# Gated linear attention with decay combined with a top-4 mixture of experts

A Trainium2 kernel in Tile, and a series of changes to it. Each change is traced through the code, then its result is given.

The kernel normalises eight sequences of 512 tokens, routes each token to four of 16 experts, and stores the normalised rows with their expert weights in `xn_d`. `sort` and `table` turn the routing into at most 143 blocks of 128 slots, each block belonging to one expert; the block loop gathers rows with `gather`, runs `gate_up` and `down` against the resident `wexp`, and writes `y_d`. Attention runs per sequence in chunks of 128 tokens, with Tensor matmuls into eight PSUM banks under the tags `a`, `k`, `m` and `d`, while Scalar and Vector evacuate them. `mixture` and `last` gather the four expert rows of each token and combine them with the shared expert, the attention projection and `x`. Tile generates the semaphores and slot waits; `on_pe` and `behind` add order on one engine in the order of tracing.

## The inputs

The reference program's inputs, by name, type and shape:

~~~text
L0_attn_x: float32 [8, 512, 512]
L0_attn_Wq: float32 [512, 512]
L0_attn_Wk: float32 [512, 512]
L0_attn_Wv: float32 [512, 512]
L0_attn_Wo: float32 [512, 512]
L0_attn_Wg1: float32 [512, 32]
L0_attn_Wg2: float32 [32, 512]
L0_attn_norm_weight: float32 [512]
L0_ffn_gate_w: float32 [16, 512]
L0_ffn_Wg: float32 [16, 512, 128]
L0_ffn_Wu: float32 [16, 512, 128]
L0_ffn_Wd: float32 [16, 128, 512]
L0_ffn_sWg: float32 [512, 128]
L0_ffn_sWu: float32 [512, 128]
L0_ffn_sWd: float32 [128, 512]
L0_ffn_shared_gate_w: float32 [512, 1]
~~~

## The kernel

This version passes the check below.

~~~python
from contextlib import ExitStack, contextmanager, nullcontext
import numpy as np
import concourse.bass as bass
import concourse.tile as tile
from concourse import mybir
from concourse._compat import with_exitstack
from concourse.ap import dram_disjoint_views
F32 = mybir.dt.float32
F16 = mybir.dt.float16
I32 = mybir.dt.int32
U32 = mybir.dt.uint32
AF = mybir.ActivationFunctionType
ALU = mybir.AluOpType
AX = mybir.AxisListType
P = 128
B, N, D = 8, 512, 512
H, HD = 16, 32
G, HG = 4, 4
C = 128
NC = N // C
NT = B * NC
KC = D // P
E, F, TOPK = 16, 128, 4
EA = E + 1
RK = HD
Q = 32
LN_EPS, RMS_EPS = 1e-5, 1e-6
BASE = 10000.0
NB = (B * N * TOPK + E * (P - 1)) // P
WE = KC * 2 * F + D
TMP = 4
FIRST = 2
NBQ = -(-NB // 4)
QUAD = 4
GROUP = 16
SWAP = [(i + HD // 2) % HD for i in range(HD)]
def shape_constants():
    f = np.float32
    c = {}
    lam = -(f(2.0) ** (f(-8.0) * (np.arange(H, dtype=f) + f(1.0)) / f(H))).astype(f)
    i = np.arange(C, dtype=f)
    diff = i[None, :] - i[:, None]
    dec = np.exp(lam[None, :, None] * np.maximum(diff, f(0.0))[:, None, :])
    c["dmask"] = np.where(diff[:, None, :] >= 0, dec, f(0.0))
    dq = np.exp(lam[:, None] * (i[None, :] + f(1.0)))
    c["dq"] = np.repeat(dq.reshape(G, HG, 1, C), HD, axis=2).reshape(G, P, C).transpose(1, 0, 2)
    c["dk"] = np.exp(lam[None, :] * (f(C) - f(1.0) - i[:, None]))
    lc = np.exp(lam * f(C))
    c["lamc"] = np.repeat(lc.reshape(G, HG, 1), HD, axis=2).reshape(G, P).T
    half = HD // 2
    theta = (f(BASE) ** (f(-2.0) * np.arange(half, dtype=f) / f(HD))).astype(f)
    ang = (np.arange(N, dtype=f)[None, :] * theta[:, None]).astype(f)
    c["cos"] = np.tile(np.cos(ang), (2 * HG, 1))
    c["sin"] = np.tile(np.concatenate([-np.sin(ang), np.sin(ang)], axis=0), (HG, 1))
    c["ident"] = np.eye(P)
    sel = np.zeros((P, H - HG + Q))
    exp = np.zeros((H, G, P))
    for g in range(G):
        for j in range(HG):
            sel[j * HD : (j + 1) * HD, H - HG + j] = 1.0 / HD
            exp[g * HG + j, g, j * HD : (j + 1) * HD] = 1.0
    c["sel"] = sel
    c["four"] = np.tile(np.eye(Q), (P // Q, P // Q))
    c["fold"] = np.tile(np.eye(Q)[:, :EA], (P // Q, 1))
    c["tri"] = np.triu(np.ones((P, P)), 1)
    c["iota_e"] = np.tile(np.arange(E), (P, 1))
    c["reset"] = np.tile((np.arange(NT) > 0)[None], (P, E)).reshape(P, E * NT)
    out = {k: np.ascontiguousarray(v.reshape(P, -1), dtype=f) for k, v in c.items()}
    out["exp"] = exp.reshape(H, D).astype(f)
    out["iota_b"] = (np.arange(P, dtype=f)[:, None] // Q * NBQ + np.arange(NBQ, dtype=f)).astype(f)
    out["whole"] = np.tile(np.arange(NB), (P, 1)).astype(np.float16)
    out["token"] = (
        np.arange(NT)[None, :] * P + np.arange(P)[:, None] - B * N // 2).astype(np.float16)
    return out
@with_exitstack
def tile_block(ctx: ExitStack, tc: tile.TileContext, a: dict, out: bass.AP):
    nc = tc.nc
    PSUM = bass.MemoryType.PSUM
    x = a["x"]
    dram = ctx.enter_context(tc.tile_pool(name="dram", bufs=1, space=bass.MemoryType.DRAM))
    const = ctx.enter_context(tc.tile_pool(name="const", bufs=1))
    pp = ctx.enter_context(tc.tile_pool(name="pp", bufs=1, space=PSUM))
    def bank(tag, name):
        return pp.tile([P, 512], F32, tag=tag, name=name, bufs={"a": 4, "k": 1, "m": 1, "d": 2}[tag])
    xn_d = dram.tile([B * N, D + E], F32, name="xn_d", tag="xn_d")
    xT_d = [dram.tile([P, KC * N], F32, name=f"xT_d{b}", tag=f"xT_d{b}") for b in range(B)]
    sh_d = [dram.tile([N, D], F32, name=f"sh_d{b}", tag=f"sh_d{b}") for b in range(B)]
    s_d = [dram.tile([N, D], F32, name=f"s_d{b}", tag=f"s_d{b}") for b in range(FIRST)]
    y_d = dram.tile([NB * P, D], F32, name="y_d", tag="y_d")
    def load(pool, name, shape, dt=F32):
        t = pool.tile(shape, dt, tag=name, name=name, bufs=1)
        flat = t if len(shape) == 2 else t.rearrange(
            "p a b -> p (a b)" if len(shape) == 3 else "p a b c -> p (a b c)")
        nc.sync.dma_start(flat, a[name])
        return t
    def load_w(pool, name):
        t = pool.tile([P, KC, D], F32, tag=name, name=name, bufs=1)
        nc.sync.dma_start(t, a[name].rearrange("(k p) n -> p k n", p=P))
        return t
    root = const.tile([P, 1], F32, tag="root", name="root")
    nc.vector.memset(root, -0.5)
    eps_rms = const.tile([P, 1], F32, tag="eps_rms", name="eps_rms")
    nc.vector.memset(eps_rms, RMS_EPS)
    left = ExitStack()
    right = ExitStack()
    ctx.enter_context(left)
    ctx.enter_context(right)
    att = ctx.enter_context(tc.tile_pool(name="att", bufs=1, side="left"))
    scr1 = left.enter_context(tc.tile_pool(name="scr1", bufs=1, side="left"))
    p1 = right.enter_context(tc.tile_pool(name="p1", bufs=1, side="right"))
    xs_of = {}
    def load_x(b):
        t = p1.tile([P, NC, D], F32, tag="x", name=f"x_{b}", bufs=3)
        rows = x[b].rearrange("(t p) d -> p t d", p=P)
        for ts in [slice(i, i + 1) for i in range(NC)] if b == 0 else [slice(0, NC)]:
            nc.sync.dma_start(t[:, ts, :], rows[:, ts, :])
        xs_of[b] = t
    load_x(0)
    ident = load(const, "ident", [P, P])
    rt_w = load(p1, "rt_w", [P, KC, Q])
    fold = load(p1, "fold", [P, EA])
    load_x(1)
    sw = p1.tile([P, WE], F32, tag="sw", name="sw", bufs=1)
    nc.sync.dma_start(sw, a["experts"][:, E, :])
    iota_e = load(p1, "iota_e", [P, E])
    tri = load(p1, "tri", [P, P])
    reset = load(p1, "reset", [P, E * NT])
    token = load(const, "token", [P, NT], F16)
    whole = load(const, "whole", [P, NB], F16)
    iota_b = load(p1, "iota_b", [P, NBQ])
    ones = p1.tile([P, P], F32, tag="ones", name="ones")
    nc.vector.memset(ones, 1.0)
    load_x(2)
    wv = load_w(const, "wv")
    wg1 = load(const, "wg1", [P, KC, Q])
    wg2 = load(const, "wg2", [P, P])
    four = load(const, "four", [P, P])
    wge = load(const, "wge", [P, D])
    wk = load_w(const, "wk")
    cos = load(const, "cos", [P, N])
    sin = load(const, "sin", [P, N])
    wq = load_w(const, "wq")
    dk = load(const, "dk", [P, H])
    lamc = load(const, "lamc", [P, G])
    dq = load(const, "dq", [P, G, C])
    dmask = load(const, "dmask", [P, H, C])
    sel = load(const, "sel", [P, H - HG + Q])
    nw = load(const, "nw", [P, G])
    wo = load_w(const, "wo")
    w4 = p1.tile([P, NT, TOPK], F32, tag="w4", name="w4")
    posi = const.tile([P, TOPK, NT], I32, tag="posi", name="posi")
    sp = const.tile([P, 2, TOPK * NT], F16, tag="slot", name="sp")
    eoff = const.tile([P, 2, NBQ], I32, tag="eoff", name="eoff")
    def of_block(what, i):
        return eoff[i // NBQ * Q : i // NBQ * Q + 1, what, i % NBQ : i % NBQ + 1]
    idx = p1.tile([P, TOPK, NT], F32, tag="idx", name="idx")
    last_pe = []
    @contextmanager
    def on_pe():
        with tc.issue_after(last_pe[-1]) if last_pe else nullcontext():
            yield
        traced = nc.cur_bb.bb.instructions
        last_pe.append(next(
            i for i in reversed(traced) if i.engine == mybir.EngineType.PE))
    def behind(engine):
        last = next(
            (i for i in reversed(nc.cur_bb.bb.instructions) if i.engine == engine), None)
        return tc.issue_after(last) if last else nullcontext()
    POOL, DVE, ACT = (
        mybir.EngineType.Pool, mybir.EngineType.DVE, mybir.EngineType.Activation)
    xT_of, xT1_of, plT_of, lg_of, h1_of, sg_of = ({} for _ in range(6))
    oh = p1.tile([P, TOPK, E, NT], F32, tag="oh", name="oh")
    mask = p1.tile([P, E, NT], F32, tag="mask", name="mask")
    def norm(b):
        xs = xs_of[b]
        mv = p1.tile([P, NC, 2], F32, tag="mv", name=f"mv_{b}", bufs=2)
        rstd = p1.tile([P, NC], F32, tag="rstd", name=f"rstd_{b}", bufs=2)
        tiles = [slice(t, t + 1) for t in range(NC)] if b == 0 else [slice(0, NC)]
        def stand(engine):
            return behind(engine) if b < 2 else nullcontext()
        def center(ts):
            for t in range(ts.start, ts.stop):
                with stand(DVE):
                    nc.vector.tensor_scalar(
                        xs[:, t, :], xs[:, t, :], mv[:, t, 0:1], rstd[:, t : t + 1],
                        ALU.subtract, ALU.mult)
        for i, ts in enumerate(tiles):
            for t in range(ts.start, ts.stop):
                st = p1.tile([P, 6], F32, tag="st", name=f"st_{b}_{t}", bufs=4)
                with stand(DVE):
                    nc.vector.bn_stats(st, xs[:, t, :])
                with stand(DVE):
                    nc.vector.bn_aggr(mv[:, t, :], st)
            with stand(POOL):
                nc.gpsimd.tensor_scalar(rstd[:, ts], mv[:, ts, 1], LN_EPS, None, ALU.add)
            with stand(POOL):
                nc.gpsimd.tensor_tensor(
                    rstd[:, ts], rstd[:, ts],
                    root.to_broadcast([P, ts.stop - ts.start]), ALU.pow)
            if i:
                center(tiles[i - 1])
        center(tiles[-1])
        nc.sync.dma_start(
            xn_d[b * N : (b + 1) * N, :D].rearrange("(t p) d -> p t d", p=P), xs)
    def turn(b):
        xs = xs_of.pop(b)
        if b:
            xT = p1.tile([P, KC, N], F32, tag="xT1", name=f"xT1_{b}", bufs=2)
        else:
            xT = xT_of[b] = att.tile([P, KC, N], F32, tag="xT", name=f"xT_{b}", bufs=1)
        xT1_of[b] = xT
        for t in range(NC):
            ps = bank("a", f"psT_{b}_{t}")
            with on_pe():
                for k in range(KC):
                    nc.tensor.transpose(
                        ps[:, k * P : (k + 1) * P], xs[:, t, k * P : (k + 1) * P], ident)
            nc.scalar.copy(
                xT[:, :, t * P : (t + 1) * P], ps.rearrange("p (k n) -> p k n", n=P))
        if b:
            nc.sync.dma_start(xT_d[b], xT.rearrange("p k n -> p (k n)"))
    def route_1(b):
        plT = bank("a", f"plT_{b}")
        with on_pe():
            for k in range(KC):
                nc.tensor.matmul(
                    plT[k * Q : (k + 1) * Q, :], lhsT=rt_w[:, k, :], rhs=xT1_of[b][:, k, :],
                    start=True, stop=True)
        lT = p1.tile([P, N], F32, tag="lT", name=f"lT_{b}", bufs=1)
        nc.vector.tensor_copy(lT, plT)
        plT_of[b] = lT
    def route_2(b):
        lT = plT_of.pop(b)
        pl = bank("a", f"pl_{b}")
        with on_pe():
            for t in range(NC):
                nc.tensor.matmul(
                    pl[:, t * EA : (t + 1) * EA], lhsT=lT[:, t * P : (t + 1) * P], rhs=fold,
                    start=True, stop=True)
        lg = p1.tile([P, NC, EA], F32, tag="lg", name=f"lg_{b}", bufs=2)
        nc.vector.tensor_copy(lg.rearrange("p t e -> p (t e)"), pl[:, : NC * EA])
        sg = p1.tile([P, NC], F32, tag="sg", name=f"sg_{b}", bufs=2)
        nc.scalar.activation(sg, lg[:, :, E], AF.Sigmoid)
        sg_of[b] = sg
        mx = p1.tile([P, NC, 8], F32, tag="mx", name=f"mx_{b}", bufs=2)
        ix = p1.tile([P, NC, 8], U32, tag="ix", name=f"ix_{b}", bufs=2)
        for t in range(NC):
            nc.vector.max(mx[:, t, :], lg[:, t, :E])
            nc.vector.max_index(ix[:, t, :], mx[:, t, :], lg[:, t, :E])
        bt = slice(b * NC, (b + 1) * NC)
        nc.vector.tensor_copy(
            idx[:, :, bt].rearrange("p r t -> p t r"), ix[:, :, :TOPK])
        e4 = p1.tile([P, NC, TOPK], F32, tag="e4", name=f"e4_{b}", bufs=2)
        nc.vector.tensor_tensor(
            e4, mx[:, :, :TOPK], mx[:, :, 0:1].to_broadcast([P, NC, TOPK]), ALU.subtract)
        nc.scalar.activation(e4, e4, AF.Exp)
        den = p1.tile([P, NC], F32, tag="den", name=f"den_{b}", bufs=2)
        nc.vector.tensor_reduce(den, e4, axis=AX.X, op=ALU.add)
        nc.vector.reciprocal(den, den)
        nc.vector.tensor_tensor(
            w4[:, bt, :], e4, den.unsqueeze(2).to_broadcast([P, NC, TOPK]), ALU.mult)
        for q in range(TOPK):
            nc.vector.tensor_tensor(
                oh[:, q, :, bt], idx[:, q, bt].unsqueeze(1).to_broadcast([P, E, NC]),
                iota_e.unsqueeze(2).to_broadcast([P, E, NC]), ALU.is_equal)
        for q in range(1, TOPK):
            nc.vector.tensor_tensor(
                mask[:, :, bt], mask[:, :, bt] if q > 1 else oh[:, 0, :, bt], oh[:, q, :, bt],
                ALU.add)
    def share_1(b):
        pg = bank("m", f"pg_{b}")
        pu = bank("d", f"pu_{b}")
        for ps, o in ((pg, 0), (pu, F)):
            with on_pe():
                for k in range(KC):
                    nc.tensor.matmul(
                        ps, lhsT=sw[:, k * 2 * F + o : k * 2 * F + o + F],
                        rhs=xT1_of[b][:, k, :], start=(k == 0), stop=(k == KC - 1))
        sl = p1.tile([P, N], F32, tag="sl", name=f"sl_{b}", bufs=2)
        nc.scalar.activation(sl, pg, AF.Silu)
        h = p1.tile([P, N], F32, tag="h1", name=f"h1_{b}", bufs=2)
        nc.vector.tensor_tensor(h, sl, pu, ALU.mult)
        h1_of[b] = h
    def share_2(b):
        h, sg = h1_of.pop(b), sg_of.pop(b)
        xT1_of.pop(b)
        sh = p1.tile([P, NC, D], F32, tag="sh1", name=f"sh1_{b}", bufs=2)
        for t in range(NC):
            py = bank("dmaa"[t], f"pys_{b}_{t}")
            with on_pe():
                nc.tensor.matmul(
                    py, lhsT=h[:, t * P : (t + 1) * P], rhs=sw[:, KC * 2 * F :],
                    start=True, stop=True)
            if t % 2:
                nc.vector.tensor_scalar(sh[:, t, :], py, sg[:, t : t + 1], None, ALU.mult)
            else:
                nc.scalar.activation(sh[:, t, :], py, AF.Copy, scale=sg[:, t : t + 1])
        nc.sync.dma_start(sh_d[b].rearrange("(t p) d -> p t d", p=P), sh)
    def sort():
        wt = p1.tile([P, NT, E], F32, tag="h1", name="wt", bufs=2)
        wr = p1.tile([P, NT, E], F32, tag="sl", name="wr", bufs=2)
        for r in range(TOPK):
            nc.gpsimd.tensor_tensor(
                wr if r else wt, oh[:, r].rearrange("p e t -> p t e"),
                w4[:, :, r : r + 1].to_broadcast([P, NT, E]), ALU.mult)
            if r:
                nc.gpsimd.tensor_tensor(wt, wt, wr, ALU.add)
        nc.sync.dma_start(xn_d[:, D:].rearrange("(t p) e -> p t e", p=P), wt)
        mf = mask.rearrange("p e t -> p (e t)")
        total = p1.tile([P, E * NT], F32, tag="lT", name="total", bufs=1)
        at = p1.tile([P, E, NT], F32, tag="at", name="at")
        af = at.rearrange("p e t -> p (e t)")
        for to, by, name in ((total, ones, "total"), (af, tri, "before")):
            ps = bank("a", f"p{name}")
            with on_pe():
                nc.tensor.matmul(ps, lhsT=by, rhs=mf, start=True, stop=True)
            nc.scalar.copy(to, ps)
        yield
        incl = p1.tile([P, E, NT], F32, tag="incl", name="incl")
        fl = incl.rearrange("p e t -> p (e t)")
        with behind(DVE):
            nc.vector.tensor_tensor_scan(fl, reset, total, 0.0, ALU.mult, ALU.add)
        ci = p1.tile([P, E], I32, tag="ci", name="ci")
        with behind(DVE):
            nc.vector.tensor_scalar(ci, incl[:, :, NT - 1], float(P - 1), None, ALU.add)
        with behind(DVE):
            nc.vector.tensor_scalar(ci, ci, 7, None, ALU.logical_shift_right)
        nb = p1.tile([P, E], F32, tag="nb", name="nb")
        with behind(DVE):
            nc.vector.tensor_copy(nb, ci)
        end = p1.tile([P, E], F32, tag="end", name="end")
        with behind(DVE):
            nc.vector.tensor_tensor_scan(end, ones[:, :E], nb, 0.0, ALU.mult, ALU.add)
        with behind(DVE):
            nc.vector.tensor_tensor(nb, end, nb, ALU.subtract)
        with behind(DVE):
            nc.vector.tensor_scalar(nb, nb, float(P), None, ALU.mult)
        yield
        with behind(DVE):
            nc.vector.tensor_tensor(fl, fl, total, ALU.subtract)
        with behind(DVE):
            nc.vector.tensor_tensor(af, af, fl, ALU.add)
        with behind(DVE):
            nc.vector.tensor_tensor(at, at, nb.unsqueeze(2).to_broadcast([P, E, NT]), ALU.add)
        yield
        oa = p1.tile([P, TOPK, E, NT], F32, tag="x", name="oa", bufs=3)
        pos = p1.tile([P, TOPK, NT], F32, tag="pos", name="pos")
        bl = p1.tile([P, 2, TOPK, NT], I32, tag="bl", name="bl")
        for r in range(TOPK):
            with behind(DVE):
                nc.vector.tensor_tensor(oa[:, r], oh[:, r], at, ALU.mult)
            with behind(DVE):
                nc.vector.tensor_reduce(
                    pos[:, r], oa[:, r].rearrange("p e t -> p t e"), axis=AX.X, op=ALU.add)
            with behind(DVE):
                nc.vector.tensor_copy(posi[:, r], pos[:, r])
            with behind(DVE):
                nc.vector.tensor_scalar(bl[:, 0, r], posi[:, r], P - 1, None, ALU.bitwise_and)
            with behind(DVE):
                nc.vector.tensor_scalar(bl[:, 1, r], posi[:, r], 7, None, ALU.logical_shift_right)
            with behind(DVE):
                nc.vector.tensor_copy(
                    sp.rearrange("p w (r t) -> p w r t", t=NT)[:, :, r], bl[:, :, r])
            yield
        cm = p1.tile([P, NBQ, E], F32, tag="xT1", name="cm", bufs=2)
        with behind(DVE):
            nc.vector.tensor_tensor(
                cm, end.unsqueeze(1).to_broadcast([P, NBQ, E]),
                iota_b.unsqueeze(2).to_broadcast([P, NBQ, E]), ALU.is_le)
        ef = p1.tile([P, NBQ], F32, tag="ef", name="ef")
        with behind(DVE):
            nc.vector.tensor_reduce(ef, cm, axis=AX.X, op=ALU.add)
        with behind(DVE):
            nc.vector.tensor_scalar(eoff[:, 0], ef, float(E - 1), float(WE), ALU.min, ALU.mult)
        with behind(DVE):
            nc.vector.tensor_scalar(eoff[:, 1], ef, float(E - 1), float(D), ALU.min, ALU.add)
        yield
    def table(room):
        acc = room[:, :NB]
        free = [2 * NB + 2]
        half = room.bitcast(F16)
        quads = GROUP // QUAD
        def part(*shape):
            n = int(np.prod(shape))
            free[0] += n
            flat = half[:, free[0] - n : free[0]]
            return flat.rearrange("p (q j) -> p q j", j=QUAD) if len(shape) == 2 else (
                flat.rearrange("p (u q j) -> p u q j", u=quads, j=QUAD))
        count = part(NB, QUAD)
        nc.scalar.copy(count, whole.unsqueeze(2).to_broadcast([P, NB, QUAD]))
        homes = [(part(quads, P, QUAD), part(quads, NB, QUAD)) for _ in range(2)]
        def rows(of, n):
            return of.rearrange("p (u j) -> p u j", j=QUAD).unsqueeze(2).to_broadcast(
                [P, of.shape[-1] // QUAD, n, QUAD])
        def make(i):
            place, block = homes[i // GROUP % 2]
            for u in range(0, quads, 2):
                us = slice(u, u + 2)
                lists = slice(i + u * QUAD, i + (u + 2) * QUAD)
                first = lists.start % NT
                def counts(n):
                    return count[:, :n].unsqueeze(1).to_broadcast([P, 2, n, QUAD])
                nc.vector.tensor_tensor(
                    place[:, us], counts(P), rows(sp[:, 0, lists], P), ALU.is_equal)
                nc.vector.tensor_tensor(
                    place[:, us], place[:, us], rows(token[:, first : first + 2 * QUAD], P),
                    ALU.mult)
                nc.vector.tensor_tensor(
                    block[:, us], counts(NB), rows(sp[:, 1, lists], NB), ALU.is_equal)
        make(0)
        yield
        for i in range(0, TOPK * NT, GROUP):
            if i + GROUP < TOPK * NT:
                make(i + GROUP)
            yield
            place, block = homes[i // GROUP % 2]
            pn = bank("a", f"pn_{i}")
            for some in ((0, 5), (5, 10), (10, GROUP)):
                with on_pe():
                    for j in range(*some):
                        nc.tensor.matmul(
                            pn[:, :NB], lhsT=place[:, j // QUAD, :, j % QUAD],
                            rhs=block[:, j // QUAD, :, j % QUAD], start=(j == 0),
                            stop=(j == GROUP - 1))
                if some[1] == GROUP:
                    if i:
                        nc.vector.tensor_tensor(acc, acc, pn[:, :NB], ALU.add)
                    else:
                        nc.vector.tensor_copy(acc, pn[:, :NB])
                yield
        t = const.tile([P, NB], I32, tag="slot", name="slot")
        nc.vector.tensor_scalar(t, acc, float(B * N // 2), None, ALU.add)
        slots.append(t)
    other = []
    def home(b):
        return other[0] if other and (b - FIRST) % 2 else att
    def load_xT(b):
        xT = home(b).tile([P, KC, N], F32, tag="xT", name=f"xT_{b}", bufs=1)
        nc.sync.dma_start(xT.rearrange("p k n -> p (k n)"), xT_d[b])
        xT_of[b] = xT
    slots = []
    scr = [scr1]
    v_of, on_of, kT_of, qT_of, qd_of, sc_of, st_of, g1_of, rs_of, kd_of = ({} for _ in range(10))
    between = [lambda: None]
    def value(b, t):
        if t == 0:
            v_of[b] = att.tile([P, NC, D], F32, tag="v", name=f"v_{b}", bufs=2)
        pv = bank("d" if t % 2 else "m", f"pv_{b}_{t}")
        for k in range(KC):
            with on_pe():
                nc.tensor.matmul(
                    pv, lhsT=xT_of[b][:, k, t * P : (t + 1) * P], rhs=wv[:, k, :],
                    start=(k == 0), stop=(k == KC - 1))
            between[0]()
        nc.scalar.copy(v_of[b][:, t, :], pv)
    def gate_1(b):
        pg1 = bank("a", f"pg1_{b}")
        with on_pe():
            for k in range(KC):
                nc.tensor.matmul(
                    pg1[k * Q : (k + 1) * Q, :], lhsT=wg1[:, k, :], rhs=xT_of[b][:, k, :],
                    start=True, stop=True)
        g1_of[b] = att.tile([P, N], F32, tag="tmp", name=f"g1_{b}", bufs=TMP)
        nc.vector.tensor_copy(g1_of[b], pg1)
    def gate_2(b):
        pf = bank("a", f"pf_{b}")
        with on_pe():
            nc.tensor.matmul(pf, lhsT=four, rhs=g1_of[b], start=True, stop=True)
        g1_of[b] = att.tile([P, N], F32, tag="tmp", name=f"g2_{b}", bufs=TMP)
        nc.vector.tensor_copy(g1_of[b], pf)
    def gate_3(b):
        on_of[b] = home(b).tile([P, G, N], F32, tag="on", name=f"on_{b}", bufs=1)
        g1 = g1_of.pop(b)
        p2s = [bank("a", f"p2_{b}_{g}") for g in range(G)]
        with on_pe():
            for g in range(G):
                gq = slice(g * Q, (g + 1) * Q)
                nc.tensor.matmul(
                    p2s[g], lhsT=wg2[gq, :], rhs=g1[gq, :], start=True, stop=True)
        for g in range(G):
            nc.scalar.activation(on_of[b][:, g, :], p2s[g], AF.Sigmoid)
    def rotated(b, g, n, w):
        ps = bank("m" if n == "k" else "d", f"p{n}_{b}_{g}")
        for k in range(KC):
            with on_pe():
                nc.tensor.matmul(
                    ps, lhsT=w[:, k, g * P : (g + 1) * P], rhs=xT_of[b][:, k, :],
                    start=(k == 0), stop=(k == KC - 1))
            between[0]()
        s = att.tile([P, N], F32, tag="tmp", name=f"s{n}_{b}_{g}", bufs=TMP)
        nc.scalar.activation(s, ps, AF.Silu)
        w_ = att.tile([P, N], F32, tag="tmp", name=f"sw{n}_{b}_{g}", bufs=TMP)
        nc.vector.stream_shuffle(w_, s, SWAP)
        r = att.tile([P, N], F32, tag=f"{n}T", name=f"{n}T_{b}_{g}", bufs=2)
        nc.vector.tensor_tensor(r, s, cos, ALU.mult)
        nc.vector.tensor_tensor(w_, w_, sin, ALU.mult)
        nc.vector.tensor_tensor(r, r, w_, ALU.add)
        return r
    def key(b, g):
        kT_of[g] = rotated(b, g, "k", wk)
    def query(b, g):
        qT_of[g] = rotated(b, g, "q", wq)
    def by_token(b, g):
        pk = bank("k", f"pk_{b}_{g}")
        with on_pe():
            for c in range(NC - 1):
                nc.tensor.transpose(
                    pk[:, c * P : (c + 1) * P], kT_of[g][:, c * C : (c + 1) * C], ident)
        kd = scr[0].tile([P, NC - 1, HG, HD], F32, tag="kd", name=f"kd_{b}_{g}")
        nc.vector.tensor_tensor(
            kd, pk[:, : (NC - 1) * P].rearrange("p (c h d) -> p c h d", c=NC - 1, d=HD),
            dk[:, g * HG : (g + 1) * HG].unsqueeze(1).unsqueeze(3).to_broadcast(
                [P, NC - 1, HG, HD]), ALU.mult)
        kd_of[g] = pk[:, (NC - 1) * P :], kd
    def scores(b, g):
        pkv, kd = kd_of.pop(g)
        with on_pe():
            for c in range(NC - 1):
                for j in range(HG):
                    h = g * HG + j
                    nc.tensor.matmul(
                        pkv[j * HD : (j + 1) * HD, c * HD : (c + 1) * HD], lhsT=kd[:, c, j, :],
                        rhs=v_of[b][:, c, h * HD : (h + 1) * HD], start=True, stop=True)
        kT, qT = kT_of.pop(g), qT_of.pop(g)
        sc_of[g] = []
        pss = [bank("a", f"ps_{b}_{g}_{j}") for j in range(HG)]
        with on_pe():
            for c in range(NC):
                cs = slice(c * C, (c + 1) * C)
                for j in range(HG):
                    hs = slice(j * HD, (j + 1) * HD)
                    nc.tensor.matmul(
                        pss[j][:, cs], lhsT=kT[hs, cs], rhs=qT[hs, cs], start=True, stop=True)
        st = scr[0].tile([P, NC - 1, HD], F32, tag="state", name=f"state_{b}_{g}")
        nc.vector.tensor_copy(st[:, 0], pkv[:, :HD])
        for c in range(1, NC - 1):
            nc.vector.scalar_tensor_tensor(
                st[:, c], st[:, c - 1], lamc[:, g : g + 1], pkv[:, c * HD : (c + 1) * HD],
                ALU.mult, ALU.add)
        st_of[g] = st
        qd = scr[0].tile([P, NC - 1, C], F32, tag="qd", name=f"qd_{b}_{g}")
        nc.vector.tensor_tensor(
            qd, qT[:, C:].rearrange("p (c t) -> p c t", t=C),
            dq[:, g].unsqueeze(1).to_broadcast([P, NC - 1, C]), ALU.mult)
        qd_of[g] = qd
        for j in range(HG):
            s = scr[0].tile([P, NC, C], F32, tag="sc", name=f"sc_{b}_{g}_{j}", bufs=4)
            nc.vector.tensor_tensor(
                s, pss[j].rearrange("p (c t) -> p c t", t=C),
                dmask[:, g * HG + j].unsqueeze(1).to_broadcast([P, NC, C]), ALU.mult)
            sc_of[g].append(s)
    def output(b, g):
        po = bank("d", f"po_{b}_{g}")
        st, qd, sc = st_of.pop(g), qd_of.pop(g), sc_of.pop(g)
        with on_pe():
            for c in range(1, NC):
                for j in range(HG):
                    hs = slice(j * HD, (j + 1) * HD)
                    nc.tensor.matmul(
                        po[hs, c * C : (c + 1) * C], lhsT=st[hs, c - 1, :], rhs=qd[hs, c - 1, :],
                        start=(c == 1), stop=False)
            for c in range(NC):
                for j in range(HG):
                    h = g * HG + j
                    nc.tensor.matmul(
                        po[j * HD : (j + 1) * HD, c * C : (c + 1) * C],
                        lhsT=v_of[b][:, c, h * HD : (h + 1) * HD],
                        rhs=sc[j][:, c], start=False, stop=(c == NC - 1))
        nc.vector.tensor_tensor(on_of[b][:, g, :], po, on_of[b][:, g, :], ALU.mult)
    def squares(b):
        pr = bank("a", f"pr_{b}")
        for g in range(G):
            sq = scr[0].tile([P, N], F32, tag="sc", name=f"sq_{b}_{g}", bufs=4)
            nc.scalar.activation(sq, on_of[b][:, g, :], AF.Square)
            with on_pe():
                for c in range(NC):
                    nc.tensor.matmul(
                        pr[c * Q : (c + 1) * Q, :C], lhsT=sel[:, H - HG - g * HG :][:, :Q],
                        rhs=sq[:, c * C : (c + 1) * C], start=(g == 0), stop=(g == G - 1))
        rs = att.tile([P, C], F32, tag="tmp", name=f"rs_{b}", bufs=TMP)
        nc.scalar.activation(rs, pr[:, :C], AF.Sqrt, bias=eps_rms, scale=1.0)
        nc.vector.reciprocal(rs, rs)
        rs_of[b] = rs
    def normed(b):
        pbs = [bank("a", f"pb_{b}_{c}") for c in range(NC)]
        rs = rs_of.pop(b)
        with on_pe():
            for g in range(G):
                for c in range(NC):
                    cq = slice(c * Q, c * Q + H)
                    nc.tensor.matmul(
                        pbs[c][:, g * C : (g + 1) * C], lhsT=wge[cq, g * P : (g + 1) * P],
                        rhs=rs[cq, :], start=True, stop=True)
        for c in range(NC):
            oc = on_of[b][:, :, c * C : (c + 1) * C]
            nc.vector.tensor_tensor(
                oc, oc, pbs[c].rearrange("p (g t) -> p g t", t=C), ALU.mult)
    def project(b, t):
        pw = bank("d", f"pw_{b}_{t}")
        with on_pe():
            for g in range(G):
                nc.tensor.matmul(
                    pw, lhsT=on_of[b][:, g, t * P : (t + 1) * P], rhs=wo[:, g, :],
                    start=(g == 0), stop=(g == G - 1))
        return pw
    def enter(b, step=lambda: None):
        key(b, 0)
        step()
        query(b, 0)
        step()
        key(b, 1)
        step()
        by_token(b, 0)
        query(b, 1)
        step()
    def sequence(b, step, projected, before=None, defer=False, also=lambda: None):
        n = b + 1
        def project_tiles(q, ts):
            if q is not None:
                for t in ts:
                    projected(q, t, project(q, t))
        fill = ([0], [1], [2], [3], [], [], [], [])
        for g in range(G):
            scores(b, g)
            step()
            if g + 2 < G:
                key(b, g + 2)
            else:
                value(n, 2 * (g - 2))
            if g == 0 and b not in on_of:
                gate_3(b)
            if g + 1 < G:
                by_token(b, g + 1)
            project_tiles(before, fill[2 * g])
            step()
            if g + 2 < G:
                query(b, g + 2)
                if g + 3 == G and n not in xT_of:
                    load_xT(n)
            elif defer:
                (gate_1, gate_2)[g - 2](n)
            if g + 2 == G:
                value(n, 1)
            project_tiles(before, fill[2 * g + 1])
            if fill[2 * g + 1] == [NC - 1]:
                on_of.pop(before, None)
            output(b, g)
            step()
        v_of.pop(b)
        if n == FIRST:
            gate_1(n)
            squares(b)
            value(n, 3)
            normed(b)
            gate_2(n)
            return
        if defer:
            gate_3(n)
        value(n, 3)
        also()
        squares(b)
        step()
        key(n, 0)
        also()
        query(n, 0)
        normed(b)
        also()
        step()
        key(n, 1)
        by_token(n, 0)
        query(n, 1)
        also()
        if not defer:
            for gate, half in ((gate_1, [0, 1]), (gate_2, [2, 3])):
                gate(n)
                project_tiles(b, half)
                also()
            on_of.pop(b)
        step()
    def last_sequence(b, step, projected, before):
        pbs_of, sums = {}, []
        def squares_of(g):
            sq = scr[0].tile([P, N], F32, tag="sq", name=f"sq_{b}_{g}", bufs=2)
            nc.scalar.activation(sq, on_of[b][:, g, :], AF.Square)
            pr = bank("k" if g + 1 == G else "a", f"pr_{b}_{g}")
            with on_pe():
                for c in range(NC):
                    nc.tensor.matmul(
                        pr[c * Q : (c + 1) * Q, :C], lhsT=sel[:, H - HG - g * HG :][:, :Q],
                        rhs=sq[:, c * C : (c + 1) * C], start=True, stop=True)
            rs = att.tile([P, C], F32, tag="tmp", name=f"rs_{b}_{g}", bufs=TMP)
            nc.scalar.activation(rs, pr[:, :C], AF.Sqrt, bias=eps_rms, scale=1.0)
            nc.vector.reciprocal(rs, rs)
            rs_of[g] = rs
        def normed_of(g):
            rs = rs_of.pop(g)
            pbs = [bank(tag, f"pb_{b}_{g}_{c}")
                   for c, tag in enumerate("mddk" if g + 1 == G else "aaaa")]
            with on_pe():
                for c in range(NC):
                    cq = slice(c * Q, c * Q + H)
                    nc.tensor.matmul(
                        pbs[c][:, :C], lhsT=wge[cq, g * P : (g + 1) * P], rhs=rs[cq, :],
                        start=True, stop=True)
            for c in range(NC):
                oc = on_of[b][:, g, c * C : (c + 1) * C]
                nc.vector.tensor_tensor(oc, oc, pbs[c][:, :C], ALU.mult)
        def add_up(t, groups):
            if t == len(sums):
                sums.append(bank("a", f"pw_{b}_{t}"))
            with on_pe():
                for g in groups:
                    nc.tensor.matmul(
                        sums[t], lhsT=on_of[b][:, g, t * P : (t + 1) * P], rhs=wo[:, g, :],
                        start=(g == 0), stop=(g == G - 1))
        def project_before(t):
            projected(before, t, project(before, t))
        for g in range(G):
            scores(b, g)
            step()
            if g + 2 < G:
                key(b, g + 2)
            if g > 1:
                project_before(2 * g - 3)
            if g:
                squares_of(g - 1)
            if g + 1 < G:
                by_token(b, g + 1)
            step()
            if g + 2 < G:
                query(b, g + 2)
            if g in (1, 2):
                project_before(2 * g - 2)
                normed_of(g - 1)
            output(b, g)
            step()
        add_up(0, (0, 1))
        normed_of(G - 2)
        add_up(1, (0, 1))
        squares_of(G - 1)
        step()
        add_up(2, (0, 1))
        add_up(0, (2,))
        add_up(1, (2,))
        normed_of(G - 1)
        step()
        add_up(3, (0, 1, 2))
        add_up(2, (2,))
        for t in range(NC):
            add_up(t, (3,))
            projected(b, t, sums[t])
        step()
    def spill(b, t, pw):
        s = att.tile([P, D], F32, tag="tmp", name=f"so_{b}_{t}", bufs=TMP)
        nc.scalar.copy(s, pw)
        nc.sync.dma_start(s_d[b][t * P : (t + 1) * P, :], s)
    def first():
        for b in range(B):
            if b + 3 < B:
                load_x(b + 3)
            route_1(b)
            yield
            share_1(b)
            yield
            if b + 2 < B:
                norm(b + 2)
            if b + 1 < B:
                turn(b + 1)
                yield
            route_2(b)
            yield
            share_2(b)
            yield
        next(sorting)
    sorting = sort()
    norm(0)
    turn(0)
    norm(1)
    pieces = first()
    for _ in range(5):
        next(pieces)
    for g in range(G):
        nc.vector.tensor_scalar(wo[:, g, :], wo[:, g, :], nw[:, g : g + 1], None, ALU.mult)
    given = 0
    def along():
        nonlocal given
        given += 9
        while given >= 5:
            given -= 5
            next(pieces, None)
    for t in range(NC):
        value(0, t)
        along()
    gate_1(0)
    gate_2(0)
    gate_3(0)
    along()
    enter(0, along)
    sequence(0, along, spill, also=lambda: next(sorting, None))
    for _ in sorting:
        pass
    right.close()
    exps = right.enter_context(
        tc.tile_pool(name="exps", bufs=1, side="right", reuse_waits="tile"))
    wexp = exps.tile([P, EA - 1, WE], F32, tag="wexp", name="wexp")
    wflat = wexp.rearrange("p e w -> p (e w)")
    LATE = 4
    for e in range(E - LATE):
        nc.sync.dma_start(wexp[:, e, :], a["experts"][:, e, :])
    filling = table(wflat[:, (E - LATE) * WE :])
    next(filling)
    between[0] = lambda: next(filling, None)
    sequence(1, lambda: None, spill)
    for _ in filling:
        pass
    between[0] = lambda: None
    slot = slots[0]
    for e in range(E - LATE, E):
        nc.sync.dma_start(wexp[:, e, :], a["experts"][:, e, :])
    left.close()
    blkp = left.enter_context(
        tc.tile_pool(name="blkp", bufs=1, side="left", reuse_waits="tile"))
    xg_of, xt_of, off_of, h_of, hT_of, done, gone = {}, {}, {}, {}, {}, [], []
    def gather(i):
        xg = blkp.tile([P, D + E], F32, tag="xg", name=f"xg_{i}", bufs=5)
        nc.gpsimd.indirect_dma_start(
            out=xg, out_offset=None, in_=xn_d,
            in_offset=bass.IndirectOffsetOnAxis(ap=slot[:, i : i + 1], axis=0))
        xg_of[i] = xg
    def transpose_x(i):
        with tc.issue_after(done[-1]) if done else nullcontext():
            _, (off_of[i],) = nc.values_load_multi_w_load_instructions(
                of_block(0, i), engines=[mybir.EngineType.PE], min_val=0,
                max_val=(E - 1) * WE, bass_reorder=False,
                skip_runtime_bounds_check_because="sort() takes the minimum with the last place")
        xg = xg_of[i]
        pt = bank("a", f"pt_{i}")
        for k in range(KC):
            nc.tensor.transpose(
                pt[:, k * P : (k + 1) * P], xg[:, k * P : (k + 1) * P], ident)
        xt = att.tile([P, KC, P], F32, tag="qT" if i % 2 else "kT", name=f"xt_{i}", bufs=2)
        nc.scalar.copy(xt.rearrange("p k t -> p (k t)"), pt)
        xt_of[i] = xt
    def gate_up(i):
        off = off_of[i]
        xt = xt_of.pop(i)
        pg = bank("k" if i % 2 else "m", f"pgu_{i}")
        for k in range(KC):
            nc.tensor.matmul(
                pg[:, : 2 * F], lhsT=xt[:, k, :], rhs=wflat[:, bass.ds(off + k * 2 * F, 2 * F)],
                start=(k == 0), stop=(k == KC - 1))
        sl = blkp.tile([P, F], F32, tag="sl", name=f"slb_{i}")
        nc.scalar.activation(sl, pg[:, :F], AF.Silu)
        nc.vector.tensor_tensor(sl, sl, pg[:, F : 2 * F], ALU.mult)
        h_of[i] = sl
    def transpose_h(i):
        ph = bank("a", f"ph_{i}")
        done.append(nc.tensor.transpose(ph[:, :P], h_of.pop(i), ident).ins)
        hT = blkp.tile([F, P], F32, tag="hT", name=f"hT_{i}")
        nc.vector.tensor_copy(hT, ph[:, :P])
        hT_of[i] = hT
    def down(i):
        py = bank("d", f"py_{i}")
        nc.tensor.matmul(
            py, lhsT=hT_of.pop(i), rhs=wflat[:, bass.ds(off_of.pop(i) + KC * 2 * F, D)],
            start=True, stop=True)
        with tc.issue_after(gone[-1]) if gone else nullcontext():
            _, (at,) = nc.values_load_multi_w_load_instructions(
                of_block(1, i), engines=[mybir.EngineType.DVE], min_val=D,
                max_val=D + E - 1, bass_reorder=False,
                skip_runtime_bounds_check_because="sort() takes the minimum with the last place")
        y = att.tile([P, D], F32, tag="tmp", name=f"y_{i}", bufs=TMP)
        gone.append(nc.vector.tensor_scalar(
            y, py, xg_of.pop(i)[:, bass.ds(at, 1)], None, ALU.mult).ins)
        nc.sync.dma_start(y_d[i * P : (i + 1) * P, :], y)
    for i in range(3):
        gather(i)
    for t in range(NC):
        spill(FIRST - 1, t, project(FIRST - 1, t))
        if t in (1, 2):
            transpose_x(t - 1)
    on_of.pop(FIRST - 1)
    for i in range(NB + 1):
        if i < NB:
            gate_up(i)
        if i == 2:
            gate_3(FIRST)
        if i + 2 < NB:
            transpose_x(i + 2)
        if i + 3 < NB:
            gather(i + 3)
        if i:
            down(i - 1)
        if i < NB:
            transpose_h(i)
    left.close()
    right.close()
    scr2 = left.enter_context(
        tc.tile_pool(name="scr2", bufs=1, side="left", reuse_waits="tile"))
    comb = right.enter_context(
        tc.tile_pool(name="comb", bufs=1, side="right", reuse_waits="tile"))
    def mixture(b, t):
        g = b * NC + t
        m = comb.tile([P, D], F32, tag="m", name=f"m_{b}_{t}", bufs=12)
        nc.sync.dma_start(m, sh_d[b][t * P : (t + 1) * P, :])
        s = None
        if b < FIRST:
            s = comb.tile([P, D], F32, tag="s", name=f"s_{b}_{t}", bufs=4)
            nc.sync.dma_start(s, s_d[b][t * P : (t + 1) * P, :])
        ys = []
        for r in range(TOPK):
            yg = comb.tile([P, D], F32, tag="yg", name=f"yg_{b}_{t}_{r}", bufs=14)
            with behind(POOL):
                nc.gpsimd.indirect_dma_start(
                    out=yg, out_offset=None, in_=y_d,
                    in_offset=bass.IndirectOffsetOnAxis(ap=posi[:, r, g : g + 1], axis=0))
            ys.append(yg)
            yield
        with behind(POOL):
            nc.gpsimd.tensor_tensor(ys[0], ys[0], ys[1], ALU.add)
        yield
        with behind(POOL):
            nc.gpsimd.tensor_tensor(ys[2], ys[2], ys[3], ALU.add)
        with behind(DVE):
            nc.vector.tensor_tensor(m, m, ys[0], ALU.add)
        yield
        with behind(DVE):
            nc.vector.tensor_tensor(m, m, ys[2], ALU.add)
        yield
        with behind(ACT):
            nc.scalar.activation(m, m, AF.Silu)
        yield
        if s is not None:
            last(b, t, m, s)
        else:
            m_of[b, t] = m
    def last(b, t, m, s):
        xo = comb.tile([P, D], F32, tag="xo", name=f"xo_{b}_{t}", bufs=4)
        nc.sync.dma_start(xo, x[b, t * P : (t + 1) * P, :])
        with behind(DVE):
            nc.vector.tensor_tensor(m, m, s, ALU.mult)
        if b + 1 == B and t % 2:
            with behind(DVE):
                nc.vector.tensor_tensor(xo, xo, m, ALU.add)
        else:
            with behind(POOL):
                nc.gpsimd.tensor_tensor(xo, xo, m, ALU.add)
        nc.sync.dma_start(out[b, t * P : (t + 1) * P, :], xo)
    m_of, active, steps = {}, [], [0, 0]
    waiting = [(q, t) for q in range(FIRST) for t in range(NC)]
    tiles = []
    for b in range(FIRST, B):
        tiles += [(b, t) for t in range(NC)]
        tiles += waiting[:2]
        waiting = waiting[2:]
    def advance():
        if steps[1] < len(tiles) and steps[0] * 5 >= steps[1] * 11:
            active.append(mixture(*tiles[steps[1]]))
            steps[1] += 1
        steps[0] += 1
        order = active[:]
        while order:
            f = order.pop(0)
            if next(f, f) is f:
                active.remove(f)
            order.reverse()
    def finish(b, t, pw):
        while (b, t) not in m_of:
            advance()
        last(b, t, m_of.pop((b, t)), pw)
    scr[0] = scr2
    other.append(comb)
    enter(FIRST)
    for b in range(FIRST, B):
        if b + 1 < B:
            load_xT(b + 1)
            sequence(b, advance, finish, b - 1 if b > FIRST else None, True)
        else:
            last_sequence(b, advance, finish, b - 1)
    while active or steps[1] < len(tiles):
        advance()
    right.close()
    left.close()
def kernel(
    L0_attn_x, L0_attn_Wq, L0_attn_Wk, L0_attn_Wv, L0_attn_Wo, L0_attn_Wg1, L0_attn_Wg2,
    L0_attn_norm_weight, L0_ffn_gate_w, L0_ffn_Wg, L0_ffn_Wu, L0_ffn_Wd, L0_ffn_sWg, L0_ffn_sWu,
    L0_ffn_sWd, L0_ffn_shared_gate_w,
):
    import concourse.bacc as bacc
    from concourse.bass_utils import run_bass_kernel_spmd
    def arr(v):
        return np.asarray(v)
    def by_rows(w):
        w = arr(w)
        lead = w.shape[:-2]
        return np.moveaxis(w.reshape(*lead, KC, P, F), -3, -2)
    def side_by_side(g, u, d):
        gu = np.concatenate([by_rows(g), by_rows(u)], axis=-1)
        return np.concatenate([gu.reshape(*gu.shape[:-2], KC * 2 * F), arr(d)], axis=-1)
    routed = side_by_side(L0_ffn_Wg, L0_ffn_Wu, L0_ffn_Wd)
    shared = side_by_side(L0_ffn_sWg, L0_ffn_sWu, L0_ffn_sWd)
    experts = np.concatenate([routed, shared[None]], axis=0).transpose(1, 0, 2)
    rt = np.zeros((D, Q), dtype=np.float32)
    rt[:, :E] = arr(L0_ffn_gate_w).T
    rt[:, E:EA] = arr(L0_ffn_shared_gate_w)
    given = {
        "x": arr(L0_attn_x), "wq": arr(L0_attn_Wq), "wk": arr(L0_attn_Wk), "wv": arr(L0_attn_Wv),
        "wo": arr(L0_attn_Wo),
        "nw": arr(L0_attn_norm_weight).reshape(G, P).T,
        "rt_w": rt.reshape(KC, P, Q).transpose(1, 0, 2).reshape(P, KC * Q),
        "experts": experts,
        **shape_constants(),
    }
    given["wg1"] = arr(L0_attn_Wg1).reshape(KC, P, RK).transpose(1, 0, 2).reshape(P, KC * RK)
    given["wg2"] = arr(L0_attn_Wg2).reshape(RK, G, P).transpose(1, 0, 2).reshape(G * RK, P)
    wge = np.zeros((P // Q, Q, D), dtype=np.float32)
    wge[:, :H] = given.pop("exp")
    given["wge"] = wge.reshape(P, D)
    nc = bacc.Bacc("TRN2", target_bir_lowering=False, num_devices=1)
    arrays, aps = {}, {}
    for name, v in given.items():
        v = np.ascontiguousarray(v)
        arrays[f"in_{name}"] = v
        aps[name] = nc.dram_tensor(
            f"in_{name}", v.shape, mybir.dt.from_np(v.dtype), kind="ExternalInput").ap()
    out = nc.dram_tensor("out_0", (B, N, D), F32, kind="ExternalOutput").ap()
    with tile.TileContext(nc) as tc:
        tile_block(tc, aps, out)
    r = run_bass_kernel_spmd(nc, [arrays], core_ids=[0])
    return r.results[0]["out_0"]
~~~

## The check

Each version is built for the chip and then run in the instruction-level simulator with its race detector on. The run must end, and the outputs must be finite and agree with the reference within bounds. A version can fail by a data race (a PSUM bank conflict among them), a semaphore race, a deadlock, NaN or inf, wrong values, a read of memory that it has not written, or a refusal by the build. The simulator fills memory that was never written with NaN and refuses most reads of bytes that still belong to an earlier tile. Tile gives a tile its slot at its first write; tiles of one tag take their slots in the order in which the code first writes them, while other ready work may be reordered; a deadlock over slots is found when the kernel is built.

## Change 1, to the kernel above

~~~diff
--- before.py
+++ after.py
@@ -442,6 +442,7 @@
     scr = [scr1]
     v_of, on_of, kT_of, qT_of, qd_of, sc_of, st_of, g1_of, rs_of, kd_of = ({} for _ in range(10))
     between = [lambda: None]
+    kept = []
     def value(b, t):
         if t == 0:
             v_of[b] = att.tile([P, NC, D], F32, tag="v", name=f"v_{b}", bufs=2)
@@ -461,13 +462,13 @@
                     pg1[k * Q : (k + 1) * Q, :], lhsT=wg1[:, k, :], rhs=xT_of[b][:, k, :],
                     start=True, stop=True)
         g1_of[b] = att.tile([P, N], F32, tag="tmp", name=f"g1_{b}", bufs=TMP)
-        nc.vector.tensor_copy(g1_of[b], pg1)
+        nc.scalar.copy(g1_of[b], pg1)
     def gate_2(b):
         pf = bank("a", f"pf_{b}")
         with on_pe():
             nc.tensor.matmul(pf, lhsT=four, rhs=g1_of[b], start=True, stop=True)
         g1_of[b] = att.tile([P, N], F32, tag="tmp", name=f"g2_{b}", bufs=TMP)
-        nc.vector.tensor_copy(g1_of[b], pf)
+        nc.scalar.copy(g1_of[b], pf)
     def gate_3(b):
         on_of[b] = home(b).tile([P, G, N], F32, tag="on", name=f"on_{b}", bufs=1)
         g1 = g1_of.pop(b)
~~~

The change moves the PSUM evacuations in `gate_1` and `gate_2` from the Vector engine to the Scalar engine and adds an empty list `kept`. Two things are to be checked: whether the Scalar copies can run without a circular wait on `tmp` slots or `a` banks, and whether the `behind(ACT)` edges in `mixture` stay acyclic when such a copy is the last Scalar instruction traced.

In the loop over `range(FIRST, B)`, `gate_1(n)` stands at g = 2 and `gate_2(n)` at g = 3. The four `tmp` tiles before `gate_1` are those of `key(b, 3)` and `query(b, 3)`, freed by the shuffles, multiplies and adds of `rotated`, traced above it. The four `a` tiles before it are the `pss` of `scores(b, 2)`, freed by that call's `dmask` multiplies. `gate_2` takes a bank freed by the multiplies of `scores(b, 3)` and another slot of `key(b, 3)`; its matmul reads `g1`. Each copy therefore waits only on earlier code, as do the copies of the calls before this loop, whose slots and banks were also last read above them, and the Trainium skill's page "PSUM — Partial Sum Buffer" lets ScalarE read PSUM.

At g = 3 only `output` stands between `gate_2` and `step()`, and it ends on Vector. The first Silu of `m` traced in that step is thus tied to the new copy by `with behind(ACT):`. The copy needs the `four` matmul, which follows older matmuls; `project(b - 1, t)` among them needs a `d` bank that `last` frees after an older Silu. Tiles `m` lie in `comb`, so no `tmp` slot waits for them. All these were traced before the copy, and the tied Silu after it, so the edges stay acyclic.

Verdict: it passes the check.

Result: the version passed the check.

## Change 2, to the kernel above

~~~diff
--- before.py
+++ after.py
@@ -284,18 +284,18 @@
     def share_2(b):
         h, sg = h1_of.pop(b), sg_of.pop(b)
         xT1_of.pop(b)
-        sh = p1.tile([P, NC, D], F32, tag="sh1", name=f"sh1_{b}", bufs=2)
         for t in range(NC):
+            sh = p1.tile([P, D], F32, tag="sh1", name=f"sh1_{b}_{t}", bufs=5)
             py = bank("dmaa"[t], f"pys_{b}_{t}")
             with on_pe():
                 nc.tensor.matmul(
                     py, lhsT=h[:, t * P : (t + 1) * P], rhs=sw[:, KC * 2 * F :],
                     start=True, stop=True)
             if t % 2:
-                nc.vector.tensor_scalar(sh[:, t, :], py, sg[:, t : t + 1], None, ALU.mult)
+                nc.vector.tensor_scalar(sh, py, sg[:, t : t + 1], None, ALU.mult)
             else:
-                nc.scalar.activation(sh[:, t, :], py, AF.Copy, scale=sg[:, t : t + 1])
-        nc.sync.dma_start(sh_d[b].rearrange("(t p) d -> p t d", p=P), sh)
+                nc.scalar.activation(sh, py, AF.Copy, scale=sg[:, t : t + 1])
+            nc.sync.dma_start(sh_d[b][t * P : (t + 1) * P, :], sh)
     def sort():
         wt = p1.tile([P, NT, E], F32, tag="h1", name="wt", bufs=2)
         wr = p1.tile([P, NT, E], F32, tag="sl", name="wr", bufs=2)
~~~

The change replaces the whole-sequence `sh1` tile in `share_2` with one `[P, D]` tile per token tile, in five buffers, each stored by its own DMA. Two things are to be checked: whether each `sh1` slot is rewritten only after the store that reads it has finished, and whether the four stores put in `sh_d[b]` the rows that `mixture` loads.

The tile of (b, t) is number 4b + t of tag `sh1`, and with `bufs=5`, from number 5 on, it takes the slot of an older tile. That older tile has two accessors: the multiply that fills it, on Scalar for even `t` and on Vector for odd, and its `nc.sync.dma_start`. Both are traced before the new first write. Tile frees a slot only after all accessors, and a store counts as finished at its full semaphore increment, so the rewrite follows the read. The store needs nothing but its own tile, so no slot wait points forward. Five tiles of 2048 bytes take 10240 bytes where two of 8192 took 16384, so `p1` shrinks.

The old pattern `"(t p) d -> p t d"` put partition p of tile t in row 128t + p. The new store writes `sh_d[b][t * P : (t + 1) * P, :]`, which is the same row, and four stores cover all 512 rows once. Partition p of `py` is token 128t + p, scaled by `sg[:, t : t + 1]`. `mixture` loads exactly that block of 128 rows, and `sh_d[b]` is a tracked DRAM tile, so each load waits for the store that filled it.

Verdict: it passes the check.

Result: the version passed the check.

## Change 3, on top of change 2

~~~diff
--- before.py
+++ after.py
@@ -9,6 +9,7 @@
 F16 = mybir.dt.float16
 I32 = mybir.dt.int32
 U32 = mybir.dt.uint32
+U16 = mybir.dt.uint16
 AF = mybir.ActivationFunctionType
 ALU = mybir.AluOpType
 AX = mybir.AxisListType
@@ -200,10 +201,19 @@
             if i:
                 center(tiles[i - 1])
         center(tiles[-1])
-        nc.sync.dma_start(
-            xn_d[b * N : (b + 1) * N, :D].rearrange("(t p) d -> p t d", p=P), xs)
+    def halves(b):
+        xs = xs_of[b]
+        for t in range(NC):
+            hs = p1.tile([P, D], F32, tag="hs", name=f"hs_{b}_{t}", bufs=3)
+            with behind(POOL):
+                nc.gpsimd.tensor_copy(
+                    hs.bitcast(U16).rearrange("p (h d) -> p h d", h=2),
+                    xs[:, t, :].bitcast(U16).rearrange("p (d h) -> p h d", h=2))
+            g = b * NC + t
+            nc.sync.dma_start(xn_d[g * P : (g + 1) * P, :D], hs)
+        xs_of.pop(b)
     def turn(b):
-        xs = xs_of.pop(b)
+        xs = xs_of[b]
         if b:
             xT = p1.tile([P, KC, N], F32, tag="xT1", name=f"xT1_{b}", bufs=2)
         else:
@@ -756,6 +766,7 @@
         nc.sync.dma_start(s_d[b][t * P : (t + 1) * P, :], s)
     def first():
         for b in range(B):
+            halves(b)
             if b + 3 < B:
                 load_x(b + 3)
             route_1(b)
@@ -820,28 +831,37 @@
     left.close()
     blkp = left.enter_context(
         tc.tile_pool(name="blkp", bufs=1, side="left", reuse_waits="tile"))
-    xg_of, xt_of, off_of, h_of, hT_of, done, gone = {}, {}, {}, {}, {}, [], []
+    ROW = D + E
+    more = att.tile([P, NC, D], F32, tag="v", name="more", bufs=2).rearrange("p t d -> p (t d)")
+    homes = [blkp.tile([P, ROW], F32, tag=f"xg{j}", name=f"xg{j}") for j in range(4)]
+    homes += [more[:, j * ROW : (j + 1) * ROW] for j in range(3)]
+    pl_of, xt_of, off_of, h_of, hT_of, done, gone = {}, {}, {}, {}, {}, [], []
+    def row(i):
+        return homes[i % len(homes)]
     def gather(i):
-        xg = blkp.tile([P, D + E], F32, tag="xg", name=f"xg_{i}", bufs=5)
-        nc.gpsimd.indirect_dma_start(
-            out=xg, out_offset=None, in_=xn_d,
-            in_offset=bass.IndirectOffsetOnAxis(ap=slot[:, i : i + 1], axis=0))
-        xg_of[i] = xg
-    def transpose_x(i):
+        if i < NB:
+            nc.gpsimd.indirect_dma_start(
+                out=row(i), out_offset=None, in_=xn_d,
+                in_offset=bass.IndirectOffsetOnAxis(ap=slot[:, i : i + 1], axis=0))
+    def turn_rows(i):
+        if i < NB:
+            pl_of[i] = att.tile([P, 2 * KC, P], U16, tag="kT", name=f"pl_{i}", bufs=2)
+            nc.sync.dma_start_transpose(pl_of[i], row(i)[:, :D].bitcast(U16))
+    def join(i):
+        if i < NB:
+            xt = att.tile([P, KC, P], F32, tag="qT", name=f"xt_{i}", bufs=2)
+            nc.scalar.copy(
+                xt.rearrange("p k t -> p (k t)").bitcast(U16).rearrange("p (n h) -> p h n", h=2),
+                pl_of.pop(i).rearrange("p (h k) t -> p h (k t)", h=2))
+            xt_of[i] = xt
+    def gate_up(i):
+        if not 0 <= i < NB:
+            return
         with tc.issue_after(done[-1]) if done else nullcontext():
             _, (off_of[i],) = nc.values_load_multi_w_load_instructions(
                 of_block(0, i), engines=[mybir.EngineType.PE], min_val=0,
                 max_val=(E - 1) * WE, bass_reorder=False,
                 skip_runtime_bounds_check_because="sort() takes the minimum with the last place")
-        xg = xg_of[i]
-        pt = bank("a", f"pt_{i}")
-        for k in range(KC):
-            nc.tensor.transpose(
-                pt[:, k * P : (k + 1) * P], xg[:, k * P : (k + 1) * P], ident)
-        xt = att.tile([P, KC, P], F32, tag="qT" if i % 2 else "kT", name=f"xt_{i}", bufs=2)
-        nc.scalar.copy(xt.rearrange("p k t -> p (k t)"), pt)
-        xt_of[i] = xt
-    def gate_up(i):
         off = off_of[i]
         xt = xt_of.pop(i)
         pg = bank("k" if i % 2 else "m", f"pgu_{i}")
@@ -849,17 +869,21 @@
             nc.tensor.matmul(
                 pg[:, : 2 * F], lhsT=xt[:, k, :], rhs=wflat[:, bass.ds(off + k * 2 * F, 2 * F)],
                 start=(k == 0), stop=(k == KC - 1))
-        sl = blkp.tile([P, F], F32, tag="sl", name=f"slb_{i}")
+        sl = blkp.tile([P, F], F32, tag="sl", name=f"slb_{i}", bufs=2)
         nc.scalar.activation(sl, pg[:, :F], AF.Silu)
         nc.vector.tensor_tensor(sl, sl, pg[:, F : 2 * F], ALU.mult)
         h_of[i] = sl
     def transpose_h(i):
+        if not 0 <= i < NB:
+            return
         ph = bank("a", f"ph_{i}")
         done.append(nc.tensor.transpose(ph[:, :P], h_of.pop(i), ident).ins)
-        hT = blkp.tile([F, P], F32, tag="hT", name=f"hT_{i}")
+        hT = blkp.tile([F, P], F32, tag="hT", name=f"hT_{i}", bufs=2)
         nc.vector.tensor_copy(hT, ph[:, :P])
         hT_of[i] = hT
     def down(i):
+        if not 0 <= i < NB:
+            return
         py = bank("d", f"py_{i}")
         nc.tensor.matmul(
             py, lhsT=hT_of.pop(i), rhs=wflat[:, bass.ds(off_of.pop(i) + KC * 2 * F, D)],
@@ -871,28 +895,26 @@
                 skip_runtime_bounds_check_because="sort() takes the minimum with the last place")
         y = att.tile([P, D], F32, tag="tmp", name=f"y_{i}", bufs=TMP)
         gone.append(nc.vector.tensor_scalar(
-            y, py, xg_of.pop(i)[:, bass.ds(at, 1)], None, ALU.mult).ins)
+            y, py, row(i)[:, bass.ds(at, 1)], None, ALU.mult).ins)
         nc.sync.dma_start(y_d[i * P : (i + 1) * P, :], y)
-    for i in range(3):
+    for i in range(4):
         gather(i)
     for t in range(NC):
         spill(FIRST - 1, t, project(FIRST - 1, t))
-        if t in (1, 2):
-            transpose_x(t - 1)
+        if t < 2:
+            turn_rows(t)
+        elif t == 2:
+            join(0)
     on_of.pop(FIRST - 1)
-    for i in range(NB + 1):
-        if i < NB:
-            gate_up(i)
+    for i in range(NB + 2):
+        turn_rows(i + 2)
+        gate_up(i)
         if i == 2:
             gate_3(FIRST)
-        if i + 2 < NB:
-            transpose_x(i + 2)
-        if i + 3 < NB:
-            gather(i + 3)
-        if i:
-            down(i - 1)
-        if i < NB:
-            transpose_h(i)
+        join(i + 1)
+        transpose_h(i - 1)
+        down(i - 2)
+        gather(i + 4)
     left.close()
     right.close()
     scr2 = left.enter_context(
~~~

The change stores normalised rows as separated 16-bit halves, replaces `transpose_x` with a DMA transpose and `join`, gathers into seven fixed homes, and deepens the block pipeline. Two things are to be checked: whether `halves`, `turn_rows` and `join` together rebuild each float of `xt` in its place, and whether each home, including those in `more`, is overwritten only after its last reader.

`halves` puts the 512 low halves of a row first and the 512 high halves behind them. `turn_rows` makes eight planes of 128 columns, four low and four high, and `join` interleaves plane k with plane k + 4, so the bits of each float meet again at `xt[p, k, t]`.

There are seven homes. In iteration i, `gather(i + 4)` takes the home of block i - 3, whose last reader, `down(i - 3)`, was traced in iteration i - 1. The three homes in `more` use 1584 of its 2048 columns. Reuse holds.

What decides is the type that carries the halves. `hs` is `F32`, written through `hs.bitcast(U16)`, and `nc.sync.dma_start(xn_d[g * P : (g + 1) * P, :D], hs)` reads it as `F32`. Each of its first 256 words per partition joins the low halves of two neighbouring floats. The exponent field of such a word is eight fraction bits of a normalised value, all ones for one pattern in 256, and a tile holds 128 × 256 = 32768 such words. `halves(0)` therefore already hands its first store NaN words. It is the check's rule on NaN that is broken: the store is a plain copy between `F32` tiles and computes nothing with these words.

Verdict: it produces NaN or inf.

Result: the version produced NaN or inf.

~~~text
NonfiniteError: hs_0_0_237 has 115 nan elements, 0.17547607421875%
~~~
